# Placement of the value-projection piece within a slot: TensorE issue order and the matching ScalarE copy order

A Trainium2 kernel in raw Bass, reviewed for correctness before it was run.

## The reference

~~~python
import numpy as np
import jax
import jax.numpy as jnp
def _softmax(x, axis=-1):
    return jax.nn.softmax(x, axis=axis)
def _gelu(x):
    return jax.nn.gelu(x, approximate=True)
def _silu(x):
    return jax.nn.silu(x)
def _sigmoid(x):
    return jax.nn.sigmoid(x)
def _layernorm(x, axis=-1, eps=1e-05):
    m = jnp.mean(x, axis=axis, keepdims=True)
    v = jnp.var(x, axis=axis, keepdims=True)
    return (x - m) / jnp.sqrt(v + eps)
def _scatter_add(tgt, idx, src, axis=0):
    return tgt.at[idx].add(src)
def _segment_sum(src, seg, n):
    return jax.ops.segment_sum(src, seg, n)
kernel_name = 'mk_adj_preln_d2_adj_r2_e9e8a5'
def setup_inputs(seed: int=0):
    np.random.seed(seed)
    _w = jnp.asarray
    def _rec_inputs():
        import jax
        import jax.numpy as jnp
        _gk = jax.random.key(seed)
        x = 7.34e-05 + 1 * jax.random.normal(jax.random.fold_in(_gk, 1), (64, 128, 256), jnp.float32)
        _a = jax.random.bernoulli(jax.random.fold_in(_gk, 2), 0.0625, (128, 128))
        _a = jnp.logical_or(_a, jnp.swapaxes(_a, -1, -2))
        _a = jnp.logical_or(_a, jnp.eye(128, dtype=bool))
        _af = _a.astype(jnp.float32)
        adj = _af
        return (x, adj)
    x, adj = _rec_inputs()
    def _L0_gnn_setup():
        import jax, jax.numpy as jnp
        import numpy as np
        B, N, D, H = (16, 1025, 256, 8)
        LN_EPS = 1e-05
        def _make_mask(key, n):
            n_proto = n - 1
            adj = jax.random.bernoulli(key, 0.03, (n_proto, n_proto)).astype(jnp.float32)
            adj = jnp.clip(adj + adj.T + jnp.eye(n_proto, dtype=jnp.float32), 0.0, 1.0)
            mask = jnp.zeros((n, n), dtype=jnp.float32)
            mask = mask.at[0, :].set(1.0).at[:, 0].set(1.0)
            mask = mask.at[1:, 1:].set(adj)
            return mask
        key = jax.random.key(seed)
        ks = jax.random.split(key, 7)
        s = 1.0 / np.sqrt(D)
        return {'x': jax.random.normal(ks[0], (B, N, D), dtype=jnp.float32), 'w_qkv': jax.random.uniform(ks[1], (D, 3 * D), dtype=jnp.float32, minval=-s, maxval=s), 'w_proj': jax.random.uniform(ks[2], (D, D), dtype=jnp.float32, minval=-s, maxval=s), 'b_proj': jnp.zeros((D,), dtype=jnp.float32), 'ln_gamma': jnp.ones((D,), dtype=jnp.float32), 'ln_beta': jnp.zeros((D,), dtype=jnp.float32), 'attn_mask': _make_mask(ks[3], N)}
    _L0_gnn_all = _L0_gnn_setup()
    _L0_gnn_in = {k: v for k, v in _L0_gnn_all.items() if k in ('w_qkv', 'w_proj', 'b_proj', 'ln_gamma', 'ln_beta')}
    del _L0_gnn_all
    def _L1_gnn_setup():
        import jax, jax.numpy as jnp
        import numpy as np
        B, N, D, H = (4, 1024, 256, 8)
        HD = D // H
        key = jax.random.key(seed)
        ks = jax.random.split(key, 10)
        x = jax.random.normal(ks[0], (B, N, D), dtype=jnp.float32)
        adj = (jax.random.uniform(ks[1], (N, N)) < 0.1).astype(jnp.float32)
        s = 1.0 / np.sqrt(D)
        Wq = jax.random.normal(ks[2], (D, D), dtype=jnp.float32) * s
        Wk = jax.random.normal(ks[3], (D, D), dtype=jnp.float32) * s
        Wv = jax.random.normal(ks[4], (D, D), dtype=jnp.float32) * s
        Wo = jax.random.normal(ks[5], (D, D), dtype=jnp.float32) * s
        bq = jnp.zeros((D,), jnp.float32)
        bk = jnp.zeros((D,), jnp.float32)
        bv = jnp.zeros((D,), jnp.float32)
        bo = jnp.zeros((D,), jnp.float32)
        return {'x': x, 'adj': adj, 'Wq': Wq, 'bq': bq, 'Wk': Wk, 'bk': bk, 'Wv': Wv, 'bv': bv, 'Wo': Wo, 'bo': bo}
    _L1_gnn_all = _L1_gnn_setup()
    _L1_gnn_in = {k: v for k, v in _L1_gnn_all.items() if k in ('Wq', 'bq', 'Wk', 'bk', 'Wv', 'bv', 'Wo', 'bo')}
    del _L1_gnn_all
    return {'x': x, 'adj': adj, 'L0_gnn_w_qkv': _L0_gnn_in['w_qkv'], 'L0_gnn_w_proj': _L0_gnn_in['w_proj'], 'L0_gnn_b_proj': _L0_gnn_in['b_proj'], 'L0_gnn_ln_gamma': _L0_gnn_in['ln_gamma'], 'L0_gnn_ln_beta': _L0_gnn_in['ln_beta'], 'L1_gnn_Wq': _L1_gnn_in['Wq'], 'L1_gnn_bq': _L1_gnn_in['bq'], 'L1_gnn_Wk': _L1_gnn_in['Wk'], 'L1_gnn_bk': _L1_gnn_in['bk'], 'L1_gnn_Wv': _L1_gnn_in['Wv'], 'L1_gnn_bv': _L1_gnn_in['bv'], 'L1_gnn_Wo': _L1_gnn_in['Wo'], 'L1_gnn_bo': _L1_gnn_in['bo']}
def reference(x, adj, L0_gnn_w_qkv, L0_gnn_w_proj, L0_gnn_b_proj, L0_gnn_ln_gamma, L0_gnn_ln_beta, L1_gnn_Wq, L1_gnn_bq, L1_gnn_Wk, L1_gnn_bk, L1_gnn_Wv, L1_gnn_bv, L1_gnn_Wo, L1_gnn_bo):
    import jax
    import jax.numpy as jnp
    def _L0_gnn_ref(x, w_qkv, w_proj, b_proj, ln_gamma, ln_beta, attn_mask):
        import jax, jax.numpy as jnp
        import numpy as np
        B, N, D, H = (16, 1025, 256, 8)
        LN_EPS = 1e-05
        def _make_mask(key, n):
            n_proto = n - 1
            adj = jax.random.bernoulli(key, 0.03, (n_proto, n_proto)).astype(jnp.float32)
            adj = jnp.clip(adj + adj.T + jnp.eye(n_proto, dtype=jnp.float32), 0.0, 1.0)
            mask = jnp.zeros((n, n), dtype=jnp.float32)
            mask = mask.at[0, :].set(1.0).at[:, 0].set(1.0)
            mask = mask.at[1:, 1:].set(adj)
            return mask
        b, n, d = x.shape
        hd = d // H
        scale = hd ** (-0.5)
        qkv = (x @ w_qkv).reshape(b, n, 3, H, hd).transpose(2, 0, 3, 1, 4)
        q, k, v = (qkv[0], qkv[1], qkv[2])
        attn = jnp.einsum('bhnd,bhmd->bhnm', q, k) * scale
        attn = jnp.where(attn_mask[None, None] == 0, -jnp.inf, attn)
        attn = jax.nn.softmax(attn, axis=-1)
        o = jnp.einsum('bhnm,bhmd->bhnd', attn, v).transpose(0, 2, 1, 3).reshape(b, n, d)
        o = o @ w_proj + b_proj
        mu = jnp.mean(o, axis=-1, keepdims=True)
        var = jnp.mean(jnp.square(o - mu), axis=-1, keepdims=True)
        ln = (o - mu) * jax.lax.rsqrt(var + LN_EPS) * ln_gamma + ln_beta
        return o + ln
    def _L1_gnn_ref(x, adj, Wq, bq, Wk, bk, Wv, bv, Wo, bo):
        import jax, jax.numpy as jnp
        import numpy as np
        B, N, D, H = (4, 1024, 256, 8)
        HD = D // H
        b, n, d = x.shape
        q = (x @ Wq + bq).reshape(b, n, H, HD)
        k = (x @ Wk + bk).reshape(b, n, H, HD)
        v = (x @ Wv + bv).reshape(b, n, H, HD)
        scores = jnp.einsum('bqhd,bkhd->bhqk', q, k) / jnp.sqrt(jnp.float32(HD))
        scores = scores + (1.0 - adj)[None, None, :, :] * -1000000000.0
        attn = jax.nn.softmax(scores, axis=-1)
        out = jnp.einsum('bhqk,bkhd->bqhd', attn, v).reshape(b, n, d)
        return out @ Wo + bo
    h = jnp.maximum(_layernorm(x, axis=-1), 0.0)
    x = x + _L0_gnn_ref(h, L0_gnn_w_qkv, L0_gnn_w_proj, L0_gnn_b_proj, L0_gnn_ln_gamma, L0_gnn_ln_beta, adj)
    h = jnp.maximum(_layernorm(x, axis=-1), 0.0)
    x = x + _L1_gnn_ref(h, adj, L1_gnn_Wq, L1_gnn_bq, L1_gnn_Wk, L1_gnn_bk, L1_gnn_Wv, L1_gnn_bv, L1_gnn_Wo, L1_gnn_bo)
    return x
_drawn_inputs = setup_inputs
def setup_inputs(seed=0):
    import zlib
    import numpy as np
    out = dict(_drawn_inputs(seed))
    spreads = {'L0_gnn_b_proj': (0.0, 0.1),
     'L0_gnn_ln_gamma': (1.0, 0.2),
     'L0_gnn_ln_beta': (0.0, 0.1),
     'L1_gnn_bq': (0.0, 0.8),
     'L1_gnn_bk': (0.0, 0.8),
     'L1_gnn_bv': (0.0, 0.1),
     'L1_gnn_bo': (0.0, 0.1)}
    factors = {'L1_gnn_Wq': 3.035, 'L1_gnn_Wk': 2.884}
    for name, (base, spread) in spreads.items():
        noise = np.random.default_rng([zlib.crc32(name.encode()), seed]).standard_normal(out[name].shape)
        drawn = base * np.exp(spread * noise) if base else spread * noise
        out[name] = jnp.asarray(drawn.astype(out[name].dtype))
    for name, factor in factors.items():
        out[name] = (out[name] * factor).astype(out[name].dtype)
    return out
~~~

## The kernel before

This version passed the check below.

~~~python
import concourse.bass as bass
from concourse import mybir
from contextlib import ExitStack
fp32 = mybir.dt.float32
fp32r = mybir.dt.float32r
ALU = mybir.AluOpType
ACT = mybir.ActivationFunctionType
BATCHES, TOK, D, HEADS = 64, 128, 256, 8
HD = D // HEADS
KC = D // 128
QUADS = 128 // HD
G = 4
GROUPS = BATCHES // G
UNITS = 2 * BATCHES
SLOTS = 8
LN_EPS = 1e-5
SCALE = float(HD) ** -0.5
MASKED_FIRST = 1e30
MASKED_SECOND = 1e9
UNIT_OF_SLOT = [(stream, b) for stream in "AB" for b in range(G)]
PIECES = [[("V", "A", i), ("T", "A", i), ("QK", "B", i)] for i in range(G)] + \
         [[("V", "B", i), ("T", "B", i), ("QK", "A", i)] for i in range(G)]
NORM_AFTER = 5
OUT_AFTER = 4
TAIL_AFTER, COPIES_AFTER = 4, 6
X_MID_SLOTS = (3, 4, 5, 6)
X_BETA_SLOTS = (5, 6, 7, 7)
FIRST_PIECES = [(kind, "A", i) for kind in ("T", "QK") for i in range(G)]
def wait_apart(engine, semaphore, value, passed):
    engine.wait_ge(semaphore, value)
    engine.sem_inc(passed, 1)
class Pass:
    def __init__(self, g, a=True, b=True, ahead=True, load=True):
        self.g, self.a, self.b, self.ahead, self.load = g, a, b, ahead, load
        self.first, self.last = not b, not a
    def active(self, slot):
        return self.a if UNIT_OF_SLOT[slot][0] == "A" else self.b
    def unit(self, slot):
        before = sum(self.active(s) for s in range(slot))
        if self.first:
            return before
        if self.last:
            return UNITS - G + before
        return self.g * SLOTS - G + before
    def pieces(self, slot):
        exists = {("V", "A"): self.a, ("V", "B"): self.b, ("T", "A"): self.ahead, ("T", "B"): self.a,
                  ("QK", "A"): self.ahead, ("QK", "B"): self.b}
        group = {("V", "A"): self.g, ("V", "B"): self.g - 1, ("T", "A"): self.g + 1, ("T", "B"): self.g,
                 ("QK", "A"): self.g + 1, ("QK", "B"): self.g - 1}
        return [(kind, stream, i, group[kind, stream]) for kind, stream, i in PIECES[slot] if exists[kind, stream]]
    def piece(self, slot, kind):
        for its_kind, stream, i, group in self.pieces(slot):
            if its_kind == kind:
                return stream, i, group
    def before(self, slot, back):
        at = slot - back
        if at >= 0:
            if not self.active(at):
                return None
            stream, b = UNIT_OF_SLOT[at]
            return stream, b, (self.g if stream == "A" else self.g - 1), self.unit(at)
        if isinstance(self.g, int) and self.g < 2:
            return None
        return "B", G + at, self.g - 2, self.unit(0) + at
HEAD_ORDER = [q + QUADS * c for q in range(QUADS) for c in range(KC)]
LAST = [("B", b, GROUPS - 1, UNITS - G + b) for b in (G - 2, G - 1)]
def each_slot(engine, slot_of):
    for slot in range(SLOTS):
        slot_of(Pass(0, b=False), slot)
    for slot in range(2):
        slot_of(Pass(1), slot)
    with engine.Fori(1, GROUPS - 2) as g:
        for slot in range(2, SLOTS):
            slot_of(Pass(g), slot)
        for slot in range(2):
            slot_of(Pass(g + 1), slot)
    for slot in range(2, SLOTS):
        slot_of(Pass(GROUPS - 2, load=False), slot)
    for slot in range(SLOTS):
        slot_of(Pass(GROUPS - 1, ahead=False, load=False), slot)
    for slot in range(SLOTS):
        slot_of(Pass(GROUPS, a=False, ahead=False, load=False), slot)
def unit_of_b(b, group):
    return (group + 1) * SLOTS - G + UNIT_OF_SLOT.index(("B", b))
def gnn_stack_kernel(nc, x, adj, w_qkv, w_proj, b_proj, ln_gamma, ln_beta,
                     Wq, bq, Wk, bk, Wv, bv, Wo, bo, out):
    ctx = ExitStack()
    with ctx:
        def sb(name, shape, dt=fp32):
            return ctx.enter_context(nc.sbuf_tensor(name, shape, dt))
        def bank(name):
            return ctx.enter_context(nc.psum_tensor(name, [128, 512], fp32))
        def sem(name):
            return ctx.enter_context(nc.semaphore(name))
        def per_stream(name):
            return {"A": sem(name + "_a"), "B": sem(name + "_b")}
        w_in = {s: sb(f"w_in_{s}", [128, KC, 3 * D]) for s in "AB"}
        w_hi = {s: sb(f"w_hi_{s}", [128, KC, 3 * D], fp32r) for s in "AB"}
        w_lo = {s: sb(f"w_lo_{s}", [128, KC, 3 * D], fp32r) for s in "AB"}
        w_out = {s: sb(f"w_out_{s}", [128, KC, D]) for s in "AB"}
        w_out_hi = {s: sb(f"w_out_hi_{s}", [128, KC, D], fp32r) for s in "AB"}
        w_out_lo = {s: sb(f"w_out_lo_{s}", [128, KC, D], fp32r) for s in "AB"}
        adjacency = sb("adjacency", [TOK, TOK])
        penalty = {s: sb(f"penalty_{s}", [TOK, TOK]) for s in "AB"}
        ident = sb("ident", [128, 128])
        gamma_row = sb("gamma_row", [128, D])
        beta_row = sb("beta_row", [128, D])
        bproj_row = sb("bproj_row", [128, D])
        bo_row = sb("bo_row", [128, D])
        bqk_col = sb("bqk_col", [128, 2 * KC])
        bv_col = sb("bv_col", [128, KC])
        bv_wide = sb("bv_wide", [128, KC, 128])
        eps_col = sb("eps_col", [128, G])
        power_col = sb("power_col", [128, G])
        x_in = sb("x_in", [TOK, G, D])
        x_beta = sb("x_beta", [TOK, G, D])
        normed = {s: sb(f"normed_{s}", [TOK, G, D]) for s in "AB"}
        hT_hi = {s: sb(f"hT_hi_{s}", [128, KC, G * TOK], fp32r) for s in "AB"}
        hT_lo = {s: sb(f"hT_lo_{s}", [128, KC, G * TOK], fp32r) for s in "AB"}
        qkT = {s: sb(f"qkT_{s}", [128, 2 * KC, G * TOK]) for s in "AB"}
        v = {s: sb(f"v_{s}", [TOK, G, D]) for s in "AB"}
        attn_out = sb("attn_out", [TOK, G, D])
        attn_ln = sb("attn_ln", [TOK, G, D])
        x_mid = sb("x_mid", [TOK, G, D])
        x_mid_bias = sb("x_mid_bias", [TOK, G, D])
        y = sb("y", [TOK, G, D])
        moments = {s: sb(f"moments_{s}", [TOK, G, 6]) for s in "ABO"}
        mean_var = {s: sb(f"mean_var_{s}", [TOK, G, 2]) for s in "ABO"}
        var_eps = {s: sb(f"var_eps_{s}", [TOK, G]) for s in "ABO"}
        rstd = {s: sb(f"rstd_{s}", [TOK, G]) for s in "ABO"}
        neg_scores = [sb(f"neg_scores{i}", [TOK, HEADS, TOK]) for i in range(2)]
        neg_max = [sb(f"neg_max{i}", [TOK, HEADS]) for i in range(2)]
        probs = [sb(f"probs{i}", [TOK, HEADS, TOK]) for i in range(2)]
        row_sum = [sb(f"row_sum{i}", [TOK, HEADS]) for i in range(2)]
        recip = sb("recip", [TOK, HEADS])
        recip_wide = sb("recip_wide", [TOK, HEADS, HD])
        probsT = sb("probsT", [TOK, HEADS, TOK])
        recipT = sb("recipT", [128, KC, TOK])
        oT = sb("oT", [128, KC, TOK])
        oT_hi = sb("oT_hi", [128, KC, TOK], fp32r)
        oT_lo = sb("oT_lo", [128, KC, TOK], fp32r)
        head_bank = [bank(f"head_bank{j}") for j in range(QUADS)]
        half_bank = [bank(f"half_bank{j}") for j in range(2)]
        recip_out_bank = bank("recip_out_bank")
        oT_bank = bank("oT_bank")
        PIECE_BANK = {"T": head_bank[0], "V": oT_bank}
        def qk_bank(p, slot):
            return half_bank[slot % 2 if p.last else 0]
        scores_ps = [head_bank[h % QUADS][:, (h // QUADS) * TOK:(h // QUADS + 1) * TOK] for h in range(HEADS)]
        rT_ps, out_ps, oT_ps = recip_out_bank[:, 0:256], recip_out_bank[:, 256:512], oT_bank[:, 0:256]
        s_w_in, s_w_out = per_stream("w_in_loaded"), per_stream("w_out_loaded")
        s_rows, s_cols, s_adj = sem("rows_loaded"), sem("cols_loaded"), sem("adj_loaded")
        s_load = [sem(f"x_loaded{b}") for b in range(G)]
        s_store = [sem(f"y_stored{b}") for b in range(G)]
        s_pool_const, s_dve_const, s_bias_mm = sem("pool_consts"), sem("dve_consts"), sem("bias_product")
        s_w_hi, s_w_lo = per_stream("w_hi_blocks"), per_stream("w_lo_blocks")
        s_scores, s_pT, s_rT = sem("scores_done"), sem("probsT_halves_done"), sem("recipT_done")
        s_pv, s_out = sem("pv_done"), sem("out_done")
        s_T, s_V, s_QK = per_stream("hT_done"), per_stream("v_done"), per_stream("qk_done")
        s_T_hi, s_T_sb = per_stream("hT_hi_copied"), per_stream("hT_lo_copied")
        s_V_sb, s_QK_sb = per_stream("v_copied"), per_stream("qk_copied")
        s_pT_sb = [sem("probsT_low_copied"), sem("probsT_high_copied")]
        s_rT_sb, s_oT_sb, s_out_read = sem("recipT_copied"), sem("oT_scaled"), sem("out_read")
        s_oT_hi, s_oT_lo = sem("oT_hi_done"), sem("oT_lo_done")
        s_passed_dve, s_passed_sp = sem("dve_waits_passed"), sem("sp_waits_passed")
        s_negmax, s_exp, s_recip = sem("masked_with_max"), sem("exp_done"), sem("recip_done")
        s_recip_wide = sem("recip_widened")
        s_moments = {s: sem(f"moments_done_{s}") for s in "ABO"}
        s_stats = {s: sem(f"stats_done_{s}") for s in "ABO"}
        s_vareps = {s: sem(f"vareps_done_{s}") for s in "ABO"}
        s_rstd = {s: sem(f"rstd_done_{s}") for s in "ABO"}
        s_norm = {s: sem(f"normed_{s}") for s in "ABO"}
        s_mid_part = sem("x_mid_parts")
        s_mid, s_mid_bias = sem("x_mid_done"), sem("x_mid_bias_done")
        s_xbeta = sem("x_beta_done")
        block = ctx.enter_context(nc.Block())
        DVE_CONSTS = 4
        @block.sync
        def _(sp):
            def load_x(b, group):
                sp.dma_start(x_in[:, b, :], x[group * G + b, :, :]).then_inc(s_load[b], 16)
            def row(target, source):
                sp.dma_start(target[:], source.rearrange("(a n) -> a n", a=1).broadcast_to([128, D])).then_inc(s_rows, 16)
            sp.dma_start(w_in["A"][:], w_qkv.rearrange("(c p) n -> p c n", p=128)).then_inc(s_w_in["A"], 16)
            for b in range(G):
                load_x(b, 0)
            sp.dma_start(adjacency[:], adj).then_inc(s_adj, 16)
            for i, w in enumerate((Wq, Wk, Wv)):
                sp.dma_start(w_in["B"][:, :, i * D:(i + 1) * D],
                             w.rearrange("(c p) n -> p c n", p=128)).then_inc(s_w_in["B"], 16)
            sp.dma_start(w_out["B"][:], Wo.rearrange("(c p) n -> p c n", p=128)).then_inc(s_w_out["B"], 16)
            with nc.allow_non_contiguous_dma(reason="bias columns, 256 floats each"):
                for t, col in ((bqk_col[:, 0:KC], bq), (bqk_col[:, KC:2 * KC], bk), (bv_col[:], bv)):
                    sp.dma_start(t, col.rearrange("(c p) -> p c", p=128)).then_inc(s_cols, 16)
            for t, source in ((bo_row, bo), (beta_row, ln_beta), (gamma_row, ln_gamma), (bproj_row, b_proj)):
                row(t, source)
            sp.dma_start(w_out["A"][:], w_proj.rearrange("(c p) n -> p c n", p=128)).then_inc(s_w_out["A"], 16)
            for b in range(G):
                sp.sem_inc(s_store[b], 16)
            def next_x(b, group):
                wait_apart(sp, s_norm["A"], (group - 1) * G + b + 1, s_passed_sp)
                wait_apart(sp, s_xbeta, (group - 1) * G + b + 1, s_passed_sp)
                load_x(b, group)
            def store(unit):
                if unit is not None and unit[0] == "B":
                    _, b, group, n = unit
                    wait_apart(sp, s_out_read, n + 1, s_passed_sp)
                    sp.dma_start(out[group * G + b, :, :], y[:, b, :]).then_inc(s_store[b], 16)
            def slot_of(p, slot):
                if p.load and slot == SLOTS - 1:
                    for b in range(G):
                        next_x(b, p.g + 2)
                store(p.before(slot, 2))
            for b in range(G):
                next_x(b, 1)
            each_slot(sp, slot_of)
            for unit in LAST:
                store(unit)
            for b in range(G):
                sp.wait_ge(s_store[b], 16 * (GROUPS + 1))
        @block.gpsimd
        def _(pool):
            nc.gpsimd.memset(ident[:], 0.0).then_inc(s_pool_const, 1)
            nc.gpsimd.memset(eps_col[:], LN_EPS).then_inc(s_pool_const, 1)
            nc.gpsimd.memset(power_col[:], -0.5).then_inc(s_pool_const, 1)
            pool.wait_ge(s_pool_const, 3)
            nc.gpsimd.affine_select(out=ident[:], in_=ident[:], compare_op=ALU.not_equal, fill=1.0, base=0,
                                    pattern=[[-1, 128]], channel_multiplier=1).then_inc(s_pool_const, 1)
            def rstd_of(kind, b, group, n=1):
                pool.wait_ge(s_stats[kind], group * G + b + n)
                nc.gpsimd.tensor_tensor(var_eps[kind][:, b:b + n], mean_var[kind][:, b:b + n, 1],
                                        eps_col[:, 0:n], ALU.add).then_inc(s_vareps[kind], n)
                pool.wait_ge(s_vareps[kind], group * G + b + n)
                nc.gpsimd.tensor_tensor(rstd[kind][:, b:b + n], var_eps[kind][:, b:b + n],
                                        power_col[:, 0:n], ALU.pow).then_inc(s_rstd[kind], n)
            def x_beta_of(b, group):
                pool.wait_ge(s_load[b], (group + 1) * 16)
                if not (isinstance(group, int) and group == 0):
                    pool.wait_ge(s_mid, (group - 1) * G + b + 1)
                nc.gpsimd.tensor_tensor(x_beta[:, b, :], x_in[:, b, :], beta_row[:], ALU.add).then_inc(s_xbeta, 1)
            def x_mid_of(b, group):
                done = (group * G + b) * 2
                pool.wait_ge(s_norm["O"], group * G + b + 1)
                nc.gpsimd.tensor_tensor(attn_ln[:, b, :], attn_ln[:, b, :], gamma_row[:],
                                        ALU.mult).then_inc(s_mid_part, 1)
                pool.wait_ge(s_mid_part, done + 1)
                nc.gpsimd.tensor_tensor(attn_out[:, b, :], attn_out[:, b, :], attn_ln[:, b, :],
                                        ALU.add).then_inc(s_mid_part, 1)
                pool.wait_ge(s_mid_part, done + 2)
                pool.wait_ge(s_xbeta, group * G + b + 1)
                nc.gpsimd.tensor_tensor(x_mid[:, b, :], attn_out[:, b, :], x_beta[:, b, :],
                                        ALU.add).then_inc(s_mid, 1)
            def x_mid_bias_of(b, group):
                pool.wait_ge(s_mid, group * G + b + 1)
                if not (isinstance(group, int) and group == 0):
                    pool.wait_ge(s_out_read, unit_of_b(b, group - 1) + 1)
                nc.gpsimd.tensor_tensor(x_mid_bias[:, b, :], x_mid[:, b, :], bo_row[:],
                                        ALU.add).then_inc(s_mid_bias, 1)
            rstd_of("A", 0, 0, n=G)
            pool.wait_ge(s_rows, 16 * 4)
            for b in range(G):
                x_beta_of(b, 0)
            pool.wait_ge(s_cols, 16 * 3)
            nc.gpsimd.tensor_copy(bv_wide[:], bv_col[:].unsqueeze(2).to_broadcast([128, KC, 128])).then_inc(s_pool_const, 1)
            pool.wait_ge(s_dve_const, DVE_CONSTS)
            def slot_of(p, slot):
                if p.a and slot in X_MID_SLOTS:
                    rstd_of("O", X_MID_SLOTS.index(slot), p.g)
                if p.first and slot in X_MID_SLOTS:
                    x_mid_of(X_MID_SLOTS.index(slot), p.g)
                if p.ahead and slot < G:
                    rstd_of("A", slot, p.g + 1)
                if p.a and slot >= G:
                    rstd_of("B", slot - G, p.g)
                if p.a and not p.first and slot in X_MID_SLOTS:
                    x_mid_of(X_MID_SLOTS.index(slot), p.g)
                for b in range(G):
                    if p.ahead and slot == X_BETA_SLOTS[b]:
                        x_beta_of(b, p.g + 1)
                if slot == 7 and p.a:
                    x_mid_bias_of(0, p.g)
                if slot in (0, 1, 2) and p.b:
                    x_mid_bias_of(slot + 1, p.g - 1)
            each_slot(pool, slot_of)
        @block.tensor
        def _(pe):
            copied = {"T": s_T_sb, "V": s_V_sb, "QK": s_QK_sb}
            def transposed_h(stream, b, group, bank):
                pe.wait_ge(s_norm[stream], group * G + b + 1)
                for c in range(KC):
                    mm = nc.tensor.transpose(bank[:, c * 128:(c + 1) * 128],
                                             normed[stream][:, b, c * 128:(c + 1) * 128], ident[:])
                mm.then_inc(s_T[stream], 1)
            def parts(a_hi, a_lo, b_hi, b_lo):
                return (a_hi, b_hi), (a_hi, b_lo), (a_lo, b_hi)
            def values(stream, b, group, bank):
                pe.wait_ge(s_T_sb[stream], group * G + b + 1)
                for t, (h, w) in enumerate(parts(hT_hi[stream], hT_lo[stream], w_hi[stream], w_lo[stream])):
                    for c in range(KC):
                        mm = nc.tensor.matmul(bank[:, 0:D], h[:, c, b * TOK:(b + 1) * TOK], w[:, c, 2 * D:3 * D],
                                              start=(t == 0 and c == 0), stop=(t == 2 and c == KC - 1))
                mm.then_inc(s_V[stream], 1)
            def queries_keys(stream, m, group, bank):
                pe.wait_ge(s_T_sb[stream], (group + 1) * G)
                for t, (h, w) in enumerate(parts(hT_hi[stream], hT_lo[stream], w_hi[stream], w_lo[stream])):
                    for c in range(KC):
                        mm = nc.tensor.matmul(bank[:], w[:, c, m * 128:(m + 1) * 128], h[:, c, :],
                                              start=(t == 0 and c == 0), stop=(t == 2 and c == KC - 1))
                mm.then_inc(s_QK[stream], 1)
            def qk_copied(p, slot, back=1):
                if slot >= back:
                    if p.piece(slot - back, "QK") is not None:
                        stream, i, group = p.piece(slot - back, "QK")
                        pe.wait_ge(s_QK_sb[stream], group * G + i + 1)
                elif not p.last:
                    pe.wait_ge(s_QK_sb["A"], (p.g + 1) * G)
            def slot_pieces(p, slot, done, kinds):
                for kind, stream, i, group in p.pieces(slot):
                    if kind not in kinds:
                        continue
                    if kind == "V":
                        if not (p.first and slot == 0):
                            pe.wait_ge(s_oT_sb, p.unit(slot) if done is None else done[3])
                        values(stream, i, group, PIECE_BANK["V"])
                    if kind == "T":
                        if p.active(slot):
                            pe.wait_ge(s_negmax, p.unit(slot) * HEADS + KC)
                        elif p.piece(slot - 1, "T") is not None:
                            its_stream, its_i, its_group = p.piece(slot - 1, "T")
                            pe.wait_ge(s_T_sb[its_stream], its_group * G + its_i + 1)
                        transposed_h(stream, i, group, PIECE_BANK["T"])
                    if kind == "QK":
                        if p.active(slot):
                            if done is not None:
                                pe.wait_ge(s_pT_sb[0], done[3] + 1)
                            else:
                                qk_copied(p, slot)
                        elif not p.last:
                            qk_copied(p, slot)
                            pe.wait_ge(s_pT_sb[0], p.unit(slot) if done is None else done[3])
                        elif slot > 1:
                            pe.wait_ge(s_QK_sb[stream], group * G + i - 1)
                        else:
                            pe.wait_ge(s_pT_sb[slot], p.unit(0) + slot - 1)
                            if slot == 0:
                                qk_copied(p, slot)
                        queries_keys(stream, i, group, qk_bank(p, slot))
            def scores(stream, b, group, n, p, slot):
                if b == 0:
                    pe.wait_ge(s_QK_sb[stream], group * G + G - 1)
                if not (p.first and slot == 0):
                    pe.wait_ge(s_negmax, n * HEADS)
                if slot > 0 and p.piece(slot - 1, "T") is not None:
                    its_stream, i, its_group = p.piece(slot - 1, "T")
                    pe.wait_ge(s_T_sb[its_stream], its_group * G + i + 1)
                if slot == 0 and not p.first:
                    pe.wait_ge(s_T_sb["B"], p.g * G)
                tokens = slice(b * TOK, (b + 1) * TOK)
                for h in range(HEADS):
                    c, lanes = h // QUADS, slice(HD * (h % QUADS), HD * (h % QUADS + 1))
                    if b == 0 and h == QUADS:
                        pe.wait_ge(s_QK_sb[stream], group * G + G)
                    nc.tensor.matmul(scores_ps[h], qkT[stream][lanes, c, tokens],
                                     qkT[stream][lanes, KC + c, tokens],
                                     start=True, stop=True).then_inc(s_scores, 1)
            def transposed_probs(n, p, slot):
                first = p is not None and p.first and slot == 1
                for half in range(2):
                    pe.wait_ge(s_exp, n * HEADS + 4 * (half + 1))
                    if not first:
                        pe.wait_ge(s_pT_sb[half], n)
                    if p is not None and half == 0:
                        qk_copied(p, slot, back=1 if p.active(slot) else 0)
                    for i in range(4):
                        mm = nc.tensor.transpose(half_bank[half][:, i * TOK:(i + 1) * TOK],
                                                 probs[(slot - 1) % 2][:, 4 * half + i, :], ident[:])
                    mm.then_inc(s_pT, 1)
                pe.wait_ge(s_recip_wide, n + 1)
                if first:
                    pe.wait_ge(s_dve_const, DVE_CONSTS)
                else:
                    pe.wait_ge(s_out_read, n)
                for c in range(KC):
                    mm = nc.tensor.transpose(rT_ps[:, c * TOK:(c + 1) * TOK],
                                             recip_wide[:, c * QUADS:(c + 1) * QUADS, :].rearrange("p h d -> p (h d)"),
                                             ident[:])
                mm.then_inc(s_rT, 1)
            def probs_values(stream, b, group, n, p, slot):
                pe.wait_ge(s_V_sb[stream], group * G + b + 1)
                if p is not None and p.piece(slot, "V") is not None:
                    its_stream, i, its_group = p.piece(slot, "V")
                    pe.wait_ge(s_V_sb[its_stream], its_group * G + i + 1)
                for half in range(2):
                    pe.wait_ge(s_pT_sb[half], n + 1)
                    if half == 0 and not (isinstance(n, int) and n == 0):
                        pe.wait_ge(s_oT_sb, n)
                    for i in range(4 * half, 4 * half + 4):
                        h = HEAD_ORDER[i]
                        c, lanes = h // QUADS, slice(HD * (h % QUADS), HD * (h % QUADS + 1))
                        mm = nc.tensor.matmul(oT_ps[lanes, c * TOK:(c + 1) * TOK],
                                              v[stream][:, b, h * HD:(h + 1) * HD],
                                              probsT[:, i, :], start=True, stop=True, skip_group_check=True)
                mm.then_inc(s_pv, 1)
            def output(stream, n):
                pe.wait_ge(s_oT_lo, n + 1)
                for t, (o, w) in enumerate(parts(oT_hi, oT_lo, w_out_hi[stream], w_out_lo[stream])):
                    for c in range(KC):
                        mm = nc.tensor.matmul(out_ps, o[:, c, :], w[:, c, :],
                                              start=(t == 0 and c == 0), stop=(t == 2 and c == KC - 1))
                mm.then_inc(s_out, 1)
            def slot_of(p, slot):
                active = p.active(slot)
                if active:
                    stream, b = UNIT_OF_SLOT[slot]
                    scores(stream, b, p.g if stream == "A" else p.g - 1, p.unit(slot), p, slot)
                second, done = p.before(slot, 2), p.before(slot, 1)
                if not active:
                    slot_pieces(p, slot, done, ("QK",))
                if second is not None:
                    output(second[0], second[3])
                if done is not None:
                    transposed_probs(done[3], p, slot)
                if active:
                    slot_pieces(p, slot, done, ("V", "T", "QK"))
                if done is not None:
                    probs_values(*done, p, slot)
                if not active:
                    slot_pieces(p, slot, done, ("T",))
            pe.wait_ge(s_pool_const, 4)
            for kind, stream, i in FIRST_PIECES:
                if kind == "T":
                    transposed_h(stream, i, 0, head_bank[i])
                if kind == "QK":
                    pe.wait_ge(s_w_lo["A"], 2)
                    if i >= 2:
                        pe.wait_ge(s_QK_sb["A"], i - 1)
                    queries_keys(stream, i, 0, half_bank[i % 2])
            pe.wait_ge(s_pool_const, 5)
            pe.wait_ge(s_w_out["B"], 16)
            for c in range(KC):
                mm = nc.tensor.matmul(out_ps, bv_wide[:, c, :], w_out["B"][:, c, :], start=(c == 0), stop=(c == KC - 1))
            mm.then_inc(s_bias_mm, 1)
            for stream in "AB":
                pe.wait_ge(s_w_lo[stream], 4)
            each_slot(pe, slot_of)
            output(LAST[0][0], LAST[0][3])
            transposed_probs(LAST[1][3], None, SLOTS)
            probs_values(*LAST[1], None, SLOTS)
            output(LAST[1][0], LAST[1][3])
        @block.scalar
        def _(act):
            def copy_piece(kind, stream, i, group, bank):
                if kind == "T":
                    act.wait_ge(s_T[stream], group * G + i + 1)
                    nc.scalar.activation(hT_hi[stream][:, :, i * TOK:(i + 1) * TOK],
                                         bank[:, 0:256].rearrange("p (c t) -> p c t", c=KC),
                                         ACT.Relu).then_inc(s_T_hi[stream], 1)
                if kind == "V":
                    act.wait_ge(s_V[stream], group * G + i + 1)
                    nc.scalar.copy(v[stream][:, i, :], bank[:, 0:D]).then_inc(s_V_sb[stream], 1)
                if kind == "QK":
                    act.wait_ge(s_QK[stream], group * G + i + 1)
                    if stream == "A":
                        nc.scalar.copy(qkT[stream][:, i, :], bank[:]).then_inc(s_QK_sb[stream], 1)
                    else:
                        nc.scalar.activation(qkT[stream][:, i, :], bank[:], ACT.Identity,
                                             bias=bqk_col[:, i:i + 1]).then_inc(s_QK_sb[stream], 1)
            def copy_qk(p, slot):
                for q in p.pieces(slot):
                    if q[0] == "QK":
                        copy_piece(*q, qk_bank(p, slot))
            def round_oT(n):
                act.wait_ge(s_oT_sb, n + 1)
                nc.scalar.copy(oT_hi[:], oT[:]).then_inc(s_oT_hi, 1)
            def probsT_low(n):
                act.wait_ge(s_pT, 2 * n + 1)
                nc.scalar.copy(probsT[:, 0:4, :].rearrange("p h t -> p (h t)"), half_bank[0][:]).then_inc(s_pT_sb[0], 1)
            def recipT_of(n):
                act.wait_ge(s_rT, n + 1)
                nc.scalar.copy(recipT[:].rearrange("p c t -> p (c t)"), rT_ps).then_inc(s_rT_sb, 1)
            def exps(n, slot, heads):
                for i in heads:
                    h = HEAD_ORDER[i]
                    act.wait_ge(s_negmax, n * HEADS + i + 1)
                    nc.scalar.activation(probs[slot % 2][:, i, :], neg_scores[slot % 2][:, i, :], ACT.Exp, scale=-1.0,
                                         bias=neg_max[slot % 2][:, h:h + 1],
                                         accum_out=row_sum[slot % 2][:, h:h + 1]).then_inc(s_exp, 1)
            def slot_of(p, slot):
                second, done = p.before(slot, 2), p.before(slot, 1)
                if second is not None:
                    round_oT(second[3])
                if not p.active(slot):
                    copy_qk(p, slot)
                if p.active(slot):
                    exps(p.unit(slot), slot, range(TAIL_AFTER))
                if done is not None:
                    probsT_low(done[3])
                if p.active(slot):
                    exps(p.unit(slot), slot, range(TAIL_AFTER, COPIES_AFTER))
                if done is not None:
                    recipT_of(done[3])
                for q in p.pieces(slot):
                    if q[0] != "QK":
                        copy_piece(*q, PIECE_BANK[q[0]])
                if p.active(slot):
                    exps(p.unit(slot), slot, range(COPIES_AFTER, HEADS - 1))
                if p.active(slot):
                    copy_qk(p, slot)
                    exps(p.unit(slot), slot, range(HEADS - 1, HEADS))
            def weights_hi(stream, block):
                if block < 3:
                    cols = slice(block * D, (block + 1) * D)
                    nc.scalar.activation(w_hi[stream][:, :, cols], w_in[stream][:, :, cols], ACT.Copy,
                                         scale=(-SCALE if block == 0 else 1.0)).then_inc(s_w_hi[stream], 1)
                else:
                    nc.scalar.copy(w_out_hi[stream][:], w_out[stream][:]).then_inc(s_w_hi[stream], 1)
            act.wait_ge(s_w_in["A"], 16)
            weights_hi("A", 0)
            weights_hi("A", 1)
            for kind, stream, i in FIRST_PIECES:
                copy_piece(kind, stream, i, 0, {"T": head_bank[i], "QK": half_bank[i % 2]}[kind])
                if kind == "T" and i == G - 1:
                    weights_hi("A", 2)
                    act.wait_ge(s_w_in["B"], 16 * 3)
                if kind == "QK" and i < 3:
                    weights_hi("B", i)
            for stream in "BA":
                act.wait_ge(s_w_out[stream], 16)
                weights_hi(stream, 3)
            each_slot(act, slot_of)
            round_oT(LAST[0][3])
            probsT_low(LAST[1][3])
            recipT_of(LAST[1][3])
            round_oT(LAST[1][3])
        @block.vector
        def _(dve):
            def moments_of(kind, source, b):
                nc.vector.bn_stats(moments[kind][:, b, :], source).then_inc(s_moments[kind], 1)
            def mean_var_of(kind, b, group):
                wait_apart(dve, s_moments[kind], group * G + b + 1, s_passed_dve)
                nc.vector.bn_aggr(mean_var[kind][:, b, :], moments[kind][:, b, :]).then_inc(s_stats[kind], 1)
            def moments_in(b, group):
                dve.wait_ge(s_load[b], (group + 1) * 16)
                moments_of("A", x_in[:, b, :], b)
            def moments_mid(b, group):
                dve.wait_ge(s_mid, group * G + b + 1)
                moments_of("B", x_mid[:, b, :], b)
            def norm(kind, target, source, b, group):
                dve.wait_ge(s_rstd[kind], group * G + b + 1)
                nc.vector.tensor_scalar(target[:, b, :], source[:, b, :], mean_var[kind][:, b, 0:1],
                                        rstd[kind][:, b:b + 1], ALU.subtract, ALU.mult).then_inc(s_norm[kind], 1)
            def recip_of(n, slot):
                dve.wait_ge(s_exp, (n + 1) * HEADS)
                nc.vector.reciprocal(recip[:], row_sum[slot % 2][:]).then_inc(s_recip, 1)
            def widen_recip(n):
                dve.wait_ge(s_recip, n + 1)
                nc.vector.tensor_copy(recip_wide[:],
                                      recip[:].unsqueeze(2).to_broadcast([TOK, HEADS, HD])).then_inc(s_recip_wide, 1)
            def probsT_high(n):
                dve.wait_ge(s_pT, 2 * n + 2)
                nc.vector.tensor_copy(probsT[:, 4:8, :].rearrange("p h t -> p (h t)"),
                                      half_bank[1][:]).then_inc(s_pT_sb[1], 1)
            def mask_max(stream, n, slot, i):
                h = HEAD_ORDER[i]
                if h < QUADS:
                    wait_apart(dve, s_scores, n * HEADS + QUADS + h + 1, s_passed_dve)
                nc.vector.tensor_tensor_reduce(out=neg_scores[slot % 2][:, i, :], in0=scores_ps[h], in1=penalty[stream][:],
                                               scale=1.0, scalar=3e38, op0=ALU.add, op1=ALU.min,
                                               accum_out=neg_max[slot % 2][:, h:h + 1]).then_inc(s_negmax, 1)
            def scale_oT(n):
                dve.wait_ge(s_pv, n + 1)
                dve.wait_ge(s_rT_sb, n + 1)
                nc.vector.tensor_tensor(oT[:].rearrange("p c t -> p (c t)"), oT_ps,
                                        recipT[:].rearrange("p c t -> p (c t)"), ALU.mult).then_inc(s_oT_sb, 1)
            def oT_rest(n):
                dve.wait_ge(s_oT_hi, n + 1)
                nc.vector.tensor_tensor(oT_lo[:], oT[:], oT_hi[:].bitcast(fp32), ALU.subtract).then_inc(s_oT_lo, 1)
            def hT_rest(stream, b, group, bank):
                dve.wait_ge(s_T_hi[stream], group * G + b + 1)
                tokens = slice(b * TOK, (b + 1) * TOK)
                nc.vector.scalar_tensor_tensor(
                    out=hT_lo[stream][:, :, tokens], in0=bank[:, 0:256].rearrange("p (c t) -> p c t", c=KC),
                    scalar=0.0, in1=hT_hi[stream][:, :, tokens].bitcast(fp32),
                    op0=ALU.max, op1=ALU.subtract).then_inc(s_T_sb[stream], 1)
            def read_output(done):
                stream, b, group, n = done
                dve.wait_ge(s_out, n + 1)
                if stream == "A":
                    nc.vector.tensor_tensor(attn_out[:, b, :], out_ps, bproj_row[:], ALU.add).then_inc(s_out_read, 1)
                else:
                    dve.wait_ge(s_mid_bias, group * G + b + 1)
                    dve.wait_ge(s_store[b], 16 * (group + 1))
                    nc.vector.tensor_tensor(y[:, b, :], out_ps, x_mid_bias[:, b, :], ALU.add).then_inc(s_out_read, 1)
            def slot_of(p, slot):
                second, done, n = p.before(slot, 2), p.before(slot, 1), p.unit(slot)
                norm_a, norm_b = p.ahead and slot < G, p.a and slot >= G
                if second is not None:
                    scale_oT(second[3])
                if p.first and slot in X_MID_SLOTS:
                    norm("O", attn_ln, attn_out, X_MID_SLOTS.index(slot), p.g)
                if norm_a:
                    moments_in(slot, p.g + 1)
                if norm_b:
                    moments_mid(slot - G, p.g)
                if norm_a:
                    mean_var_of("A", slot, p.g + 1)
                if norm_b:
                    mean_var_of("B", slot - G, p.g)
                if second is not None:
                    oT_rest(second[3])
                for head in range(HEADS):
                    if p.active(slot):
                        mask_max(UNIT_OF_SLOT[slot][0], n, slot, head)
                    if head == 1 and done is not None:
                        recip_of(done[3], slot - 1)
                    if head == 2 and done is not None:
                        widen_recip(done[3])
                    if head == OUT_AFTER - 1 and second is not None:
                        read_output(second)
                    if head == NORM_AFTER - 1 and norm_a:
                        norm("A", normed["A"], x_in, slot, p.g + 1)
                    if head == NORM_AFTER - 1 and norm_b:
                        norm("B", normed["B"], x_mid, slot - G, p.g)
                if p.a and not p.first and slot in X_MID_SLOTS:
                    norm("O", attn_ln, attn_out, X_MID_SLOTS.index(slot), p.g)
                if done is not None:
                    probsT_high(done[3])
                if second is not None and second[0] == "A":
                    dve.wait_ge(s_out_read, second[3] + 1)
                    moments_of("O", attn_out[:, second[1], :], second[1])
                for q in p.pieces(slot):
                    if q[0] == "T":
                        hT_rest(*q[1:], PIECE_BANK["T"])
                if second is not None and second[0] == "A":
                    mean_var_of("O", second[1], p.g)
            def weights_lo(stream, block):
                dve.wait_ge(s_w_hi[stream], block + 1)
                if block < 3:
                    cols = slice(block * D, (block + 1) * D)
                    nc.vector.scalar_tensor_tensor(out=w_lo[stream][:, :, cols], in0=w_in[stream][:, :, cols],
                                                   scalar=(-SCALE if block == 0 else 1.0),
                                                   in1=w_hi[stream][:, :, cols].bitcast(fp32),
                                                   op0=ALU.mult, op1=ALU.subtract).then_inc(s_w_lo[stream], 1)
                else:
                    nc.vector.tensor_tensor(w_out_lo[stream][:], w_out[stream][:], w_out_hi[stream][:].bitcast(fp32),
                                            ALU.subtract).then_inc(s_w_lo[stream], 1)
            for b in range(G):
                moments_in(b, 0)
            for b in range(G):
                mean_var_of("A", b, 0)
            for b in range(G):
                norm("A", normed["A"], x_in, b, 0)
            weights_lo("A", 0)
            weights_lo("A", 1)
            for kind, stream, i in FIRST_PIECES:
                if kind == "T":
                    hT_rest(stream, i, 0, head_bank[i])
                    if i == G - 1:
                        weights_lo("A", 2)
                if kind == "QK" and i < 3:
                    weights_lo("B", i)
            dve.wait_ge(s_adj, 16)
            dve.wait_ge(s_cols, 16 * 3)
            nc.vector.tensor_scalar(penalty["A"][:], adjacency[:], 0.0, MASKED_FIRST,
                                    ALU.is_equal, ALU.mult).then_inc(s_dve_const, 1)
            nc.vector.tensor_scalar(penalty["B"][:], adjacency[:], 1.0, -MASKED_SECOND,
                                    ALU.subtract, ALU.mult).then_inc(s_dve_const, 1)
            nc.vector.tensor_scalar(bqk_col[:, 0:KC], bqk_col[:, 0:KC], -SCALE, None, ALU.mult).then_inc(s_dve_const, 1)
            for stream in "BA":
                weights_lo(stream, 3)
            dve.wait_ge(s_rows, 16 * 4)
            dve.wait_ge(s_bias_mm, 1)
            nc.vector.tensor_tensor(bo_row[:], out_ps, bo_row[:], ALU.add).then_inc(s_dve_const, 1)
            dve.wait_ge(s_dve_const, DVE_CONSTS)
            each_slot(dve, slot_of)
            for last in LAST:
                scale_oT(last[3])
                oT_rest(last[3])
                if last is LAST[0]:
                    recip_of(LAST[1][3], SLOTS - 1)
                    widen_recip(LAST[1][3])
                    read_output(last)
                    probsT_high(LAST[1][3])
            read_output(LAST[1])
_INS = ["x", "adj", "L0_gnn_w_qkv", "L0_gnn_w_proj", "L0_gnn_b_proj", "L0_gnn_ln_gamma", "L0_gnn_ln_beta",
        "L1_gnn_Wq", "L1_gnn_bq", "L1_gnn_Wk", "L1_gnn_bk", "L1_gnn_Wv", "L1_gnn_bv", "L1_gnn_Wo", "L1_gnn_bo"]
def kernel(**inputs):
    import numpy as np
    import concourse.bacc as bacc
    from concourse.bass_utils import run_bass_kernel_spmd
    nc = bacc.Bacc("TRN2", target_bir_lowering=False, num_devices=1)
    arrays, args = {}, []
    for name in _INS:
        a = np.ascontiguousarray(inputs[name])
        arrays[f"in_{name}"] = a
        args.append(nc.dram_tensor(f"in_{name}", a.shape, mybir.dt.from_np(a.dtype), kind="ExternalInput").ap())
    args.append(nc.dram_tensor("out_x", (BATCHES, TOK, D), fp32, kind="ExternalOutput").ap())
    gnn_stack_kernel(nc, *args)
    return run_bass_kernel_spmd(nc, [arrays], core_ids=[0]).results[0]["out_x"]
~~~

## The change

The change issues each active slot's value projection right after the slot's scores, ahead of the output projection and the probability transposes, so TensorE has work while the softmax of the previous unit finishes. ScalarE then copies the value result before the reciprocal transpose, and the hT copy still follows that transpose. The piece keeps its PSUM bank and its own waits. The prologue, the inactive slots and the tail keep their order.

~~~diff
--- before.py
+++ after.py
@@ -413,16 +413,15 @@
                 if active:
                     stream, b = UNIT_OF_SLOT[slot]
                     scores(stream, b, p.g if stream == "A" else p.g - 1, p.unit(slot), p, slot)
                 second, done = p.before(slot, 2), p.before(slot, 1)
-                if not active:
-                    slot_pieces(p, slot, done, ("QK",))
+                slot_pieces(p, slot, done, ("V",) if active else ("QK",))
                 if second is not None:
                     output(second[0], second[3])
                 if done is not None:
                     transposed_probs(done[3], p, slot)
                 if active:
-                    slot_pieces(p, slot, done, ("V", "T", "QK"))
+                    slot_pieces(p, slot, done, ("T", "QK"))
                 if done is not None:
                     probs_values(*done, p, slot)
                 if not active:
                     slot_pieces(p, slot, done, ("T",))
@@ -496,13 +495,14 @@
                 if done is not None:
                     probsT_low(done[3])
                 if p.active(slot):
                     exps(p.unit(slot), slot, range(TAIL_AFTER, COPIES_AFTER))
-                if done is not None:
-                    recipT_of(done[3])
-                for q in p.pieces(slot):
-                    if q[0] != "QK":
-                        copy_piece(*q, PIECE_BANK[q[0]])
+                for kind in "VT":
+                    if kind == "T" and done is not None:
+                        recipT_of(done[3])
+                    for q in p.pieces(slot):
+                        if q[0] == kind:
+                            copy_piece(*q, PIECE_BANK[kind])
                 if p.active(slot):
                     exps(p.unit(slot), slot, range(COPIES_AFTER, HEADS - 1))
                 if p.active(slot):
                     copy_qk(p, slot)
~~~

## The check

The check is the build for the chip, then a run in the instruction-level simulator with its race detector on. The run must end, and the outputs must be finite and agree with the reference within bounds. The ways it can end:

A. it passes
B. a data race: two accesses to the same memory (SBUF, PSUM or DRAM) that nothing orders, a PSUM bank conflict among them
C. a semaphore race: a wait that different increments can meet, or an increment or clear that is not ordered with a wait and can change what the wait sees
D. deadlock or hang: instructions wait on each other for ever, whether the build finds the cycle, the simulator stops, or the run times out
E. NaN or inf turns up in an output or on the way
F. wrong values: finite, but they differ from the reference by more than the check allows
G. a read of memory that was never written or still holds another tile's data, or an access out of bounds
H. the build refuses the kernel: no space, an operand or instruction that the hardware rules do not allow, or a check of the builder such as low-precision accumulation
I. the chip stops the program with an error

## The review, before the run

The moved piece is `values(...)`, which writes `oT_bank[:, 0:D]`. `scale_oT` on DVE reads the same 256 columns as `oT_ps`. `copy_piece("V", ...)` on ScalarE reads them too, and `probs_values` writes them. Where `done` exists, each V write therefore needs two things finished: `scale_oT` of unit n-2, and the ScalarE copy of the previous slot's V.

**Against `scale_oT`: safe.** V waits `s_oT_sb >= done[3]`, or `p.unit(slot)` when `done` is None. That covers every earlier unit that used the bank. `output(second)` waits for the later `s_oT_lo`, so moving V ahead of it adds no dependency.

**Deadlock: none found.** TensorE now runs scores, V, output, probability transposes, T, QK, then `probs_values`. ScalarE runs `probsT_low`, V copy, `recipT_of`, T copy. `scale_oT(second)` needs only `s_pv` and `s_rT_sb` from the previous slot. No cycle arises.

**Semaphore counts: unchanged.** No increment is added or dropped, and every `s_V`, `s_V_sb` and `s_rT_sb` target stays the same.

**hT reuse: safe.** V still precedes T on TensorE, so `s_T` fires only after V has read the old `hT` columns.

**`v` reuse: safe.** The next copy into a `v` slice waits `s_V` of a V piece that TensorE issues after the `probs_values` that read the slice.

**Against the previous V copy.** Three cases arise.

- Steady state: the previous slot's `probs_values` waits `s_V_sb` for that slot's own piece. Safe.
- Pass 0 and pass 1, slot 0 to slot 1: slot 0 has `done` None, so no `probs_values` ran. However, `scores` in slot 1 waits `s_T_sb["A"]` for slot 0's T piece (5 in pass 0, 9 in pass 1). ScalarE copies V before T, and DVE's `hT_rest` follows the T copy. Safe through that chain.
- Last pass (`Pass(GROUPS, a=False, ahead=False, load=False)`), slot 4 to slot 5: this is the place that deserves the least trust.

In the last pass, slots 0 to 3 are inactive, so `before(4, 1)` and `before(4, 2)` are None. Slot 4 (unit 124) issues V B 0 of group 15 and runs no `probs_values`, so TensorE does not wait on `s_V_sb` there. Its T and QK pieces do not exist, because `a` and `ahead` are False.

In slot 5, `scores` (unit 125) waits only `s_negmax >= 1000`. The `s_T_sb` wait is skipped since `p.piece(4, "T")` is None, and `b == 1` skips the `s_QK_sb` waits. V B 1 then waits `s_oT_sb >= 124`, met once unit 123 was scaled in slot 1, and `s_T_sb["B"] >= 62`, met in the previous pass.

None of these follows ScalarE's copy of V B 0. `s_negmax` comes from DVE, whose slot 4 work is eight `mask_max` calls that wait only on scores. On ScalarE the V B 0 copy sits behind exps 0 to 5 of unit 124.

So TensorE's write of V B 1 to `oT_bank[:, 0:256]` is unordered with ScalarE's read of V B 0 from the same columns.

The old order closed this. `transposed_probs(124)` ran before V B 1 and waited `s_exp >= 1000`, and exps 6 and 7 come after the V copy on ScalarE. The new order puts that wait after the write. The `s_V_sb` wait in slot 5's `probs_values` also comes after it.

The Trainium skill's "PSUM — Partial Sum Buffer" says a TensorE write and a ScalarE read of one bank and quadrant must be kept apart by semaphores, so this pair is also a possible bank collision. With typical timing the copy may well finish first, so values could come out right. A happens-before race detector still reports the missing edge.

Slots 5 to 6 and 6 to 7 of the last pass are covered by `probs_values`. Shapes, dtypes and arithmetic are untouched.

Chances: A 6%, B 88%, C 1%, D 1%, E 0.5%, F 2%, G 0.5%, H 0.5%, I 0.5%.

Forecast: B.

## The result

The version failed with a data race.

~~~text
PsumBankConflict: PSUM bank conflict (core 0): PE WRITE(oT_bank) and the earlier Activation READ(oT_bank) both use PSUM bank 7, partitions 0-31, and nothing orders them: the earlier instruction is Activation instruction #1759 and engine PE is only synchronized with Activation instructions through #1752. Two engines may not access one 2048-byte PSUM bank within the same 32-partition quadrant at the same time, reads included and whether or not their bytes overlap (here partitions 0-127 on Activation and 0-127 on PE): the bank is one single-ported RAM per partition and the hardware does not arbitrate. On trn2 the NEFF runs to completion and NRT reports TRAINIUM_NC_ERROR_TYPE_PSUM_COLLISION (NRT_EXEC_COMPLETED_WITH_ERR, code 1004), a colliding read can return corrupted data and a colliding Activation or DVE write is mostly dropped; measured for every pairing of a PE write, an Activation read or write and a DVE read or write in one block, clean across quadrants and across banks. Order the two with a semaphore wait, or put them on different banks. (neuron-cc's scheduler fences such pairs, in a pass concourse does not run; Tile serializes the accesses to each PSUM bank.)
Prior Instruction I-4096 : ACT TensorCopy wait:S[v_done_b]>=61 out=[dt.float32@v_B_set:[[1024, 128], [1, 256]]] in=[dt.float32@oT_bank_set:[[512, 128], [1, 256]]]  update:S[v_copied_b]++1
Current Instruction I-2839 :  PE Matmult wait:S[hT_lo_copied_b]>=62 out=[dt.float32@oT_bank_set:[[512, 128], [1, 256]]] in=[dt.float32r@w_hi_B_set+512:[[1536, 128], [1, 256]], dt.float32r@hT_hi_B_set+128:[[1024, 128], [1, 128]]] start_tensor_calc=True stop_tensor_calc=False tile_size=(128, 128) tile_position=(0, 0) 
~~~

## The repair

A later version passed the same check. Against the failing version:

~~~diff
--- before.py
+++ after.py
@@ -321,6 +321,9 @@
                     if kind == "V":
                         if not (p.first and slot == 0):
                             pe.wait_ge(s_oT_sb, p.unit(slot) if done is None else done[3])
+                        if done is not None and p.before(slot, 2) is None:
+                            its_stream, its_b, its_group, _ = done
+                            pe.wait_ge(s_V_sb[its_stream], its_group * G + its_b + 1)
                         values(stream, i, group, PIECE_BANK["V"])
                     if kind == "T":
                         if p.active(slot):
~~~

## Why

The fault is in the tensor half of the change. `slot_pieces(p, slot, done, ("V",) if active else ("QK",))` now runs before `transposed_probs(done[3], p, slot)`.

The printed waits locate the pair. The reader waits `S[v_done_b]>=61`. In `copy_piece` the target is `group * G + i + 1`, so this is ScalarE's copy of V B 0 of group 15 (15·4 + 0 + 1). The writer waits `S[hT_lo_copied_b]>=62`, so it is the first matmul of `values` for V B 1 of group 15. Both belong to the last pass: the copy to slot 4 and the write to slot 5.

Slots 0 to 3 of that pass are inactive, so in slot 4 both `done` and `second` are None and no `probs_values` runs. Up to V B 1, these are TensorE's waits in slot 5:

- `scores` of unit 125 waits `s_negmax` at 125·8 = 1000, which DVE raises from the scores alone. It skips its `s_T_sb` wait because slot 4 has no T piece.
- V B 1 waits `s_oT_sb >= 124`, met by unit 123's scaling in slot 1.
- V B 1 waits `s_T_sb["B"] >= 62`, met in the previous pass.

None of them follows the copy.

The newest ScalarE work TensorE has waited for is the QK B 3 copy of slot 3. `scores` of unit 124 waits for it at `h == QUADS` (`s_QK_sb["B"]` at 64). After that copy ScalarE runs exps 0 to 5 and then the V B 0 copy, which is seven instructions later. That matches the tool's #1752 and #1759, if waits are counted as part of the instruction they guard, as the printout suggests.

The old order was safe by a side effect. `transposed_probs` of unit 124 came first, and its second half waits `s_exp` at 124·8 + 8 = 1000. Exps 6 and 7 follow the V copy on ScalarE. The first half's wait, 996, would not have been enough.

The repair adds `pe.wait_ge(s_V_sb[its_stream], its_group * G + its_b + 1)` before `values`. In slot 5 this is `s_V_sb["B"] >= 61`, the very increment carried by the reported copy. This is a real cure: the write cannot start before the read has completed. It cannot deadlock, because everything that copy and the exps ahead of it wait for on TensorE, V B 0 and the scores of unit 124 included, is issued there before the new wait.

The condition `done is not None and p.before(slot, 2) is None` holds in three places that have a V piece:

- Slot 1 of pass 0, with target 1, and slot 1 of pass 1, with target 5. Both waits are redundant. `scores` there already waits for slot 0's T piece, whose hT copy follows the V copy on ScalarE.
- Slot 5 of the last pass, the only place where the wait is needed.

Where `p.before(slot, 2)` exists, the previous slot's `probs_values` has already waited for its own V copy. Where `done` is None (slot 0 of passes 0 and 1, slot 4 of the last pass), either no V copy came before or an earlier `probs_values` has waited for it.

The ScalarE half of the change has nothing to do with the fault. In slot 4 `done` is None, so `recipT_of` does not run there and the copy order is the same either way.

The repaired version passed, so the check found no second conflict. The evidence does not settle whether the two instructions would really have overlapped, or whether any value would have come out wrong.

## On a chip

It can do harm: the missing order is real in the code, and the Trainium skill's page "PSUM — Partial Sum Buffer" says that a TensorE write overlapping a ScalarE read in one bank and quadrant is not arbitrated, raises a collision error and can return wrong data to the reader. The copy could also pick up V B 1's products, since both use the same 256 columns. Whether the two overlap in time on a chip is not shown.

## The review in hindsight

The review was right, and named the slot, the two pieces and the bank. The tool printed that bank, and its printed waits lead to those two pieces. What decided it was treating the passes with inactive slots separately from the steady state: "Slot 4 (unit 124) issues V B 0 of group 15 and runs no `probs_values`, so TensorE does not wait on `s_V_sb` there." It then listed every wait ahead of the slot 5 write with its number, and found that none follows the copy. It also found what had ordered the pair before, the `s_exp >= 1000` wait in `transposed_probs`.

Its reading of pass 0 and pass 1 holds as well: the repair's extra waits there are redundant.

One remark, "With typical timing the copy may well finish first", rests on no measured time. The forecast did not depend on it.

## What to carry to other kernels

When a write to a shared PSUM bank is issued earlier on its engine, list the waits it used to stand behind, including those written for other buffers, and check which of them also ordered it after each earlier reader of the bank on another engine. Redo that list for the first and last passes of a software pipeline, where missing stages take their waits with them. Where the order hung on such a side effect, wait directly on the semaphore that the reader increments.
